# A change to a kernel

A Trainium2 kernel in Tile for eight cores. Each change is traced through the code before it is run; then its result is given, and at the end why.

## The inputs

From the reference program:

~~~python
kernel_name = 'mk_recurrent_d1_jaxref_r8_fd75f4'
~~~

The reference program's inputs, by name, type and shape, before any split over the cores:

~~~text
L0_attn_hidden: bfloat16 [2, 1024, 128]
L0_attn_norm1_w: bfloat16 [128]
L0_attn_norm2_w: bfloat16 [128]
L0_attn_g_wq: bfloat16 [128, 128]
L0_attn_g_kv_down: bfloat16 [128, 32]
L0_attn_g_k_up: bfloat16 [32, 32]
L0_attn_g_v_up: bfloat16 [32, 32]
L0_attn_g_wo: bfloat16 [128, 128]
L0_attn_l_wq: bfloat16 [128, 128]
L0_attn_l_wk: bfloat16 [128, 32]
L0_attn_l_wv: bfloat16 [128, 32]
L0_attn_l_wo: bfloat16 [128, 128]
L0_ffn_router_weight: bfloat16 [8, 128]
L0_ffn_router_bias: bfloat16 [8]
L0_ffn_gate_up_proj: bfloat16 [8, 512, 128]
L0_ffn_gate_up_proj_bias: bfloat16 [8, 512]
L0_ffn_down_proj: bfloat16 [8, 128, 256]
L0_ffn_down_proj_bias: bfloat16 [8, 128]
~~~

## The kernel

This version passes the check below.

~~~python
import numpy as np
import ml_dtypes
import concourse.bass as bass
from concourse import mybir
F32 = mybir.dt.float32
I32 = mybir.dt.int32
BF = mybir.dt.bfloat16
AF = mybir.ActivationFunctionType
ALU = mybir.AluOpType
AX = mybir.AxisListType
CORES = ("core_a", "core_b", "hbm")
G4 = ("core_b", "hbm")
GROUPS = [list(range(8))]
def input_shard_spec():
    return {
        "L0_attn_hidden": ("core_a", None, None),
        "L0_attn_g_wq": (None, G4),
        "L0_attn_g_k_up": (None, G4),
        "L0_attn_g_v_up": (None, G4),
        "L0_ffn_gate_up_proj": (CORES, None, None),
        "L0_ffn_gate_up_proj_bias": (CORES, None),
        "L0_ffn_down_proj": (CORES, None, None),
    }
def _rope_table(pos, base):
    inv = 1.0 / base ** (np.arange(0, 8, 2, dtype=np.float32) / np.float32(8))
    ang = pos[:, None].astype(np.float32) * inv[None, :].astype(np.float32)
    c, s = np.cos(ang), np.sin(ang)
    C = np.repeat(c, 2, axis=1)
    S = np.stack([-s, s], axis=-1).reshape(len(pos), 8)
    return np.stack([C, S], axis=1).astype(np.float32)
def _tables():
    g = _rope_table(np.arange(1024), 1000000.0).reshape(8, 128, 2, 8).transpose(1, 0, 2, 3)
    l = _rope_table(np.arange(288), 10000.0).reshape(3, 96, 2, 8).transpose(1, 0, 2, 3)
    cons = np.zeros((128, 176), np.float32)
    cons[:, :128] = g.reshape(128, 128)
    cons[:96, 128:] = l.reshape(96, 48)
    per = np.zeros((8, 128, 336), ml_dtypes.bfloat16)
    flags = np.zeros((8, 128, 8), np.float32)
    for c in range(8):
        b, j = divmod(c, 4)
        flags[c, :, 4 * b:4 * b + 4] = 1.0
        for kt, (q0, w) in enumerate(QW):
            kk = 96 * kt + np.arange(96)[:, None]
            qq = q0 + np.arange(w)[None, :]
            d = qq - kk
            m = (d >= 0) & (d < 32)
            if j == 0:
                m &= kk >= 32
            per[c, :96, QOFF[kt]:QOFF[kt] + w] = m
    per[:, :, 320:336] = flags.view(ml_dtypes.bfloat16)
    return cons, per
QW = ((32, 96), (96, 128), (192, 96))
QOFF = (0, 96, 224)
SCALE = float(1 / np.sqrt(8))
PMAX = float(7.0 * (1.0 + np.tanh(0.851 * 7.0)))
LATE = 5
def kernel(tc, ins, outs):
    nc = tc.nc
    cons_np, per_np = _tables()
    dr = dict(cons=nc.inline_tensor(cons_np, name="ropec"), per=nc.inline_tensor(per_np, name="percore"))
    with tc.sbuf_pool(name="sb", bufs=1) as sb, tc.sbuf_pool(name="wk", bufs=2) as wk, \
            tc.psum_pool(name="ps", bufs=1) as ps:
        aw = sb.tile([128, 8, 768], BF, name="aw")
        got = sb.tile([32, 8, 288], BF, name="got")
        ao = sb.tile([128, 2, 8, 128], BF, name="ao")
        with tc.manual_schedule():
            with tc.collective(replica_groups=GROUPS, shared_outs=[aw[:], got[:], ao[:, 0], ao[:, 1]], sems=4) as cc:
                _body(tc, nc, ins, outs[0], dr, sb, wk, ps, cc, aw, got, ao)
def _body(tc, nc, ins, out, dr, sb, wk, ps, cc, aw, got, ao):
    V, A, T, P = nc.vector, nc.scalar, nc.tensor, nc.gpsimd
    x = ins["L0_attn_hidden"][0]
    r_w, r_a, r_o0, r_o1 = cc.sems
    def S_(dt=F32, n=1024):
        return ps.tile([128, n], dt, name="s", tag="s", bufs=2)
    def F_(dt=F32, n=512):
        return ps.tile([128, n], dt, name="f", tag="f", bufs=3)
    def tl(shape, dt, name):
        return sb.tile(shape, dt, name=name)
    def fill(eng, ap, val):
        two = np.array([val, val], ml_dtypes.bfloat16).view(np.float32)[0]
        eng.memset(ap.bitcast(F32), float(two))
    xa = tl([128, 8, 128], BF, "xa")
    xr = x.rearrange("(t p) d -> p t d", p=128)
    n1 = tl([128, 1], BF, "n1")
    wg = tl([128, 64], BF, "wg")
    kvu = tl([32, 16], BF, "kvu")
    cons = tl([128, 176], F32, "cons")
    nc.sync.dma_start(out=xa[:, 0:4], in_=xr[:, 0:4])
    nc.scalar.dma_start(out=n1[:], in_=ins["L0_attn_norm1_w"][:].unsqueeze(1))
    nc.sync.dma_start(out=wg[:, 32:64], in_=ins["L0_attn_g_kv_down"][:, :])
    nc.scalar.dma_start(out=wg[:, 0:32], in_=ins["L0_attn_g_wq"][:, :])
    nc.sync.dma_start(out=kvu[:, 0:8], in_=ins["L0_attn_g_k_up"][:, :])
    nc.scalar.dma_start(out=kvu[:, 8:16], in_=ins["L0_attn_g_v_up"][:, :])
    nc.sync.dma_start(out=xa[:, 4:8], in_=xr[:, 4:8])
    nc.sync.dma_start(out=cons[:], in_=dr["cons"][:, :])
    tabg = cons[:, 0:128].rearrange("p (t c d) -> p t c d", t=8, c=2)
    tabl = cons[0:96, 128:176].rearrange("p (t c d) -> p t c d", t=3, c=2)
    we = tl([128, 4, 128], BF, "we")
    wd = tl([128, 256], BF, "wd")
    gub = tl([128, 4], BF, "gub")
    nc.sync.dma_start(out=we[:], in_=ins["L0_ffn_gate_up_proj"][0].rearrange("(c p) d -> p c d", p=128))
    nc.sync.dma_start(out=gub[:], in_=ins["L0_ffn_gate_up_proj_bias"][0].rearrange("(c p) -> p c", p=128))
    nc.sync.dma_start(out=wd[:], in_=ins["L0_ffn_down_proj"][0])
    pid = nc.sync.partition_id()
    j = pid % 4
    xf = tl([128, 2, 128], BF, "xf")
    nc.sync.dma_start(out=xf[:], in_=x[bass.ds(j * 256, 256), :].rearrange("(t p) d -> p t d", p=128))
    xh = tl([32, 128], BF, "xh")
    nc.sync.dma_start(out=xh[:], in_=x[bass.ds((j * 256 + 992) % 1024, 32), :])
    rw = tl([8, 128], BF, "rw")
    nc.sync.dma_start(out=rw[:], in_=ins["L0_ffn_router_weight"][:, :])
    rb = tl([1, 8], BF, "rb")
    nc.sync.dma_start(out=rb[:], in_=ins["L0_ffn_router_bias"][:].unsqueeze(0))
    db = tl([8, 128], BF, "db")
    nc.sync.dma_start(out=db[:], in_=ins["L0_ffn_down_proj_bias"][:, :])
    per = tl([128, 336], BF, "per")
    nc.sync.dma_start(out=per[:], in_=dr["per"][bass.ds(pid, 1)].rearrange("o p f -> p (o f)"))
    flg = per[0:32, 320:336].bitcast(F32)
    wo4 = tl([32, 4, 128], BF, "wo4")
    nc.sync.dma_start(out=wo4[:], in_=ins["L0_attn_g_wo"].rearrange("(g p) d -> p g d", p=32))
    n2 = tl([128, 1], BF, "n2")
    nc.sync.dma_start(out=n2[:], in_=ins["L0_attn_norm2_w"][:].unsqueeze(1))
    wl = tl([128, 192], BF, "wl")
    nc.sync.dma_start(out=wl[:, 0:128], in_=ins["L0_attn_l_wq"][:, :])
    nc.sync.dma_start(out=wl[:, 128:160], in_=ins["L0_attn_l_wk"][:, :])
    nc.sync.dma_start(out=wl[:, 160:192], in_=ins["L0_attn_l_wv"][:, :])
    wo2 = tl([128, 128], BF, "wo2")
    nc.sync.dma_start(out=wo2[:], in_=ins["L0_attn_l_wo"][:, :])
    onec = tl([128, 1], BF, "onec")
    V.memset(onec[:], 1.0)
    scr = tl([128, 2], F32, "scr")
    A.activation(scr[:, 0:1], onec[:], AF.Sqrt)
    wm = tl([128, 512], BF, "wm")
    fill(V, wm[:], 0.0)
    eye = tl([128, 128], BF, "eye")
    fill(P, eye[:], 0.0)
    P.affine_select(out=eye[:], in_=eye[:], compare_op=ALU.not_equal, fill=1.0, base=0,
                    pattern=[[-1, 128]], channel_multiplier=1)
    cen = tl([128, 128], BF, "cen")
    V.tensor_scalar(cen[:], eye[:], -1.0 / 128, None, op0=ALU.add)
    zq = tl([128, 8, 4, 32], BF, "zq")
    zk = tl([128, 8, 4, 32], BF, "zk")
    va = tl([128, 8, 16], BF, "va")
    fill(V, zq[:].rearrange("p t h d -> p (t h d)"), 0.0)
    fill(V, zk[:].rearrange("p t h d -> p (t h d)"), 0.0)
    fill(P, va[:].rearrange("p t d -> p (t d)"), 1.0)
    cm = tl([128, 128], BF, "cm")
    fill(P, cm[:], 0.0)
    P.affine_select(out=cm[:], in_=cm[:], compare_op=ALU.is_ge, fill=-30000.0, base=0,
                    pattern=[[1, 128]], channel_multiplier=-1)
    kz = tl([128, 4, 1024], BF, "kz")
    eyef = tl([128, 128], F32, "eyef")
    P.tensor_copy(eyef[:], eye[:])
    one = tl([1, 128], BF, "one")
    P.memset(one[:], 1.0)
    mine = tl([32, 8, 288], BF, "mine")
    P.memset(mine[:, :, 0:32], 0.0)
    w2 = tl([128, 352], BF, "w2")
    n2f = tl([128, 1], F32, "n2f")
    wo8 = tl([32, 8, 128], BF, "wo8")
    zl = tl([96, 3, 4, 4, 32], BF, "zl")
    zlk = tl([96, 3, 4, 32], BF, "zlk")
    vl = tl([96, 3, 4, 160], BF, "vl")
    ol = tl([96, 160], BF, "ol")
    vl40 = vl[:].rearrange("p t g (i s) -> p t g i s", s=40)
    ol40 = ol[:].rearrange("p (i s) -> p i s", s=40)
    fill(P, zl[:].rearrange("p t i g d -> p (t i g d)"), 0.0)
    fill(P, zlk[:].rearrange("p t g d -> p (t g d)"), 0.0)
    fill(P, ol[:], 0.0)
    P.memset(ol40[:, :, 0:8], 1.0)
    fill(P, vl[:].rearrange("p t g c -> p (t g c)"), 0.0)
    acc = ps.tile([128, 512], F32, name="acc")
    def warm(n, w=512):
        for _ in range(n):
            T.matmul(acc[:, 0:w], lhsT=wm[:, 0:128], rhs=wm[:, 0:w], start=True, stop=True)
    def newton(y, u, p, n):
        it = wk.tile([128, 64], I32, name="rs_i")[0:p, 0:n]
        t1 = wk.tile([128, 64], F32, name="rs_t")[0:p, 0:n]
        V.tensor_single_scalar(it, u.bitcast(I32), 1, op=ALU.arith_shift_right)
        yield
        V.tensor_scalar(it, it, -1.0, float(0x5F3759DF), op0=ALU.mult, op1=ALU.add)
        yield
        y0 = it.bitcast(F32)
        for k in range(2):
            V.tensor_tensor(t1, y0, y0, op=ALU.mult)
            yield
            V.scalar_tensor_tensor(t1, t1, -0.5, u, op0=ALU.mult, op1=ALU.mult)
            yield
            V.scalar_tensor_tensor(y, t1, 1.5, y0, op0=ALU.add, op1=ALU.mult)
            yield
            y0 = y
    warm(4)
    mn = tl([128, 128], BF, "mn")
    V.tensor_scalar(mn[:], cen[:], n1[:], None, op0=ALU.mult)
    pw = F_()
    T.matmul(pw[0:32, 64:192], lhsT=wg[:, 32:64], rhs=mn[:], start=True, stop=True)
    T.matmul(pw[:, 0:32], lhsT=mn[:], rhs=wg[:, 0:32], start=True, stop=True)
    kdT = tl([32, 128], BF, "kdT")
    A.copy(kdT[:], pw[0:32, 64:192])
    w1 = tl([128, 88], BF, "w1")
    xT = tl([128, 1024], BF, "xT")
    qT = tl([128, 1024], BF, "qT")
    kT = tl([128, 1024], BF, "kT")
    st = tl([128, 11, 6], F32, "st")
    mv = tl([128, 11, 2], F32, "mv")
    uu = tl([128, 8, 6], F32, "uu")
    t5 = tl([128, 8], F32, "t5")
    rr = tl([128, 8, 6], F32, "rr")
    uo = tl([128, 3], F32, "uo")
    ro = tl([128, 3], F32, "ro")
    nm = tl([128, 3], F32, "nm")
    P.memset(uo[:], 1.0)
    sq = tl([128, 8, 40], F32, "sq")
    ra = tl([128, 8, 40], F32, "ra")
    rb_ = tl([128, 8, 40], F32, "rb_")
    ms = tl([128, 8, 5], F32, "ms")
    H = (slice(0, 4), slice(4, 8))
    qk4 = lambda ap: ap.rearrange("p t (h d) -> p t h d", d=8)
    tb = lambda hf, c: tabg[:, H[hf], c].unsqueeze(2).to_broadcast([128, 4, 5, 8])
    def xt_front(hf):
        p = F_(BF, 1024)
        for t in range(4):
            T.transpose(p[:, t * 128:(t + 1) * 128], xa[:, 4 * hf + t], eye[:])
        return p
    def stats(hf):
        for t in range(4 * hf, 4 * hf + 4):
            V.bn_stats(st[:, t], xa[:, t])
        for t in range(4 * hf, 4 * hf + 4):
            V.bn_aggr(mv[:, t], st[:, t])
    ppv = [S_()[:, 0:512].rearrange("p (t c) -> p t c", t=4) for _ in range(2)]
    def proj(hf):
        for t in range(4):
            T.matmul(ppv[hf][:, t, 0:88], lhsT=xT[:, (4 * hf + t) * 128:(4 * hf + t + 1) * 128], rhs=w1[:],
                     start=True, stop=True)
        A.activation(sq[:, H[hf]], ppv[hf][:, :, 0:40], AF.Square)
    p0 = xt_front(0)
    A.copy(xT[:, 0:512], p0[:, 0:512])
    stats(0)
    T.matmul(pw[:, 32:48], lhsT=kdT[:], rhs=kvu[:], start=True, stop=True)
    sw_in = pw[:, 0:40].rearrange("p (c two) -> p c two", two=2)
    sw_out = w1[:, 40:80].rearrange("p (c two) -> p c two", two=2)
    V.tensor_copy(sw_out[:, :, 0], sw_in[:, :, 1])
    V.tensor_copy(sw_out[:, :, 1], sw_in[:, :, 0])
    V.tensor_copy(w1[:, 0:40], pw[:, 0:40])
    V.tensor_copy(w1[:, 80:88], pw[:, 40:48])
    proj(0)
    p1 = xt_front(1)
    A.copy(xT[:, 512:1024], p1[:, 0:512])
    stats(1)
    proj(1)
    wc = tl([128, 4, 128], BF, "wc")
    P.tensor_tensor(wc[:], we[:], we[:, :, 0:1].to_broadcast([128, 4, 128]), op=ALU.subtract)
    P.tensor_copy(wc[:, 0:2, 0:1], gub[:, 0:2].unsqueeze(2))
    P.tensor_scalar(wc[:, 2:4, 0:1], gub[:, 2:4].unsqueeze(2), 1.0, None, op0=ALU.add)
    fill(P, kz[:].rearrange("p h n -> p (h n)"), 0.0)
    mw = tl([128, 768], BF, "mw")
    pe = F_(BF, 1024)
    for c in range(2):
        T.transpose(pe[:, 512 + c * 128:512 + (c + 1) * 128], wd[:, c * 128:(c + 1) * 128], eye[:])
    for c in range(4):
        T.transpose(pe[:, c * 128:(c + 1) * 128], wc[:, c], eye[:])
    V.tensor_reduce(ms[:, H[0]], qk4(sq[:, H[0]]), axis=AX.X, op=ALU.add)
    V.tensor_tensor(qk4(ra[:, H[0]]), qk4(ppv[0][:, :, 0:40]), tb(0, 0), op=ALU.mult)
    V.tensor_scalar(uu[:, :, 5], mv[:, 0:8, 1], 1.0 + 1e-6, 1e-11, op0=ALU.mult, op1=ALU.add)
    V.tensor_reduce(ms[:, H[1]], qk4(sq[:, H[1]]), axis=AX.X, op=ALU.add)
    V.tensor_scalar(t5[:], uu[:, :, 5], 1e-6, None, op0=ALU.mult)
    V.tensor_tensor(qk4(rb_[:, H[0]]), qk4(ppv[0][:, :, 40:80]), tb(0, 1), op=ALU.mult)
    V.scalar_tensor_tensor(uu[:, :, 0:5], ms[:], 0.125, t5[:].unsqueeze(2).to_broadcast([128, 8, 5]),
                           op0=ALU.mult, op1=ALU.add)
    P.tensor_tensor(ra[:, H[0]], ra[:, H[0]], rb_[:, H[0]], op=ALU.add)
    A.activation(rr[:], uu[:], AF.Sqrt)
    A.activation(scr[:, 1:2], onec[:], AF.Exp)
    A.copy(mw[:], pe[:, 0:768])
    inc_w = cc.remote_dma_broadcast_einops(aw[:], mw[:], remote_sem=r_w, repeat="R p f -> S p R f")
    V.tensor_tensor(qk4(ra[:, H[1]]), qk4(ppv[1][:, :, 0:40]), tb(1, 0), op=ALU.mult)
    rf = rr[:].rearrange("p t c -> p (t c)")
    V.reciprocal(rf, rf)
    def norm_k(hf):
        V.tensor_tensor(zk[:, H[hf], :, 0:8], ra[:, H[hf], 32:40].unsqueeze(2).to_broadcast([128, 4, 4, 8]),
                        rr[:, H[hf], 4:5].unsqueeze(3).to_broadcast([128, 4, 4, 8]), op=ALU.mult)
    def norm_q(hf, eng=V):
        eng.tensor_tensor(zq[:, H[hf], :, 0:8], qk4(ra[:, H[hf]])[:, :, 0:4],
                          rr[:, H[hf], 0:4].unsqueeze(3).to_broadcast([128, 4, 4, 8]), op=ALU.mult)
    def norm_v(hf):
        V.tensor_tensor(va[:, H[hf], 0:8], ppv[hf][:, :, 80:88],
                        rr[:, H[hf], 5:6].to_broadcast([128, 4, 8]), op=ALU.mult)
    def turn(hf, z):
        pk = F_(BF, 1024)
        for t in range(4):
            T.transpose(pk[:, t * 128:(t + 1) * 128], z[:, 4 * hf + t].rearrange("p h d -> p (h d)"), eye[:])
        return pk
    norm_k(0)
    pk = turn(0, zk)
    norm_q(0)
    pq = turn(0, zq)
    A.copy(kT[:, 0:512], pk[:, 0:512])
    norm_v(0)
    for t in range(2):
        V.bn_stats(st[:, 8 + t], xf[:, t])
    V.bn_stats(st[0:32, 10], xh[:])
    V.tensor_copy(qT[:, 0:512], pq[:, 0:512])
    V.tensor_tensor(qk4(rb_[:, H[1]]), qk4(ppv[1][:, :, 40:80]), tb(1, 1), op=ALU.mult)
    norm_v(1)
    V.tensor_tensor(ra[:, H[1]], ra[:, H[1]], rb_[:, H[1]], op=ALU.add)
    norm_k(1)
    norm_q(1)
    xn = tl([128, 3, 128], F32, "xn")
    for t in range(2):
        V.bn_aggr(mv[:, 8 + t], st[:, 8 + t])
    V.bn_aggr(mv[0:32, 10], st[0:32, 10])
    V.tensor_scalar(uo[:, 0:2], mv[:, 8:10, 1], 1e-5, None, op0=ALU.add)
    V.tensor_scalar(uo[0:32, 2:3], mv[0:32, 10:11, 1], 1e-5, None, op0=ALU.add)
    for _ in newton(ro[:], uo[:], 128, 3):
        pass
    for t in range(2):
        V.tensor_scalar(xn[:, t], xf[:, t], mv[:, 8 + t, 0:1], ro[:, t:t + 1],
                        op0=ALU.subtract, op1=ALU.mult)
    V.tensor_scalar(xn[0:32, 2], xh[:], mv[0:32, 10, 0:1], ro[0:32, 2:3], op0=ALU.subtract, op1=ALU.mult)
    def prep1():
        pk, pq = turn(1, zk), turn(1, zq)
        yield
        V.tensor_copy(kT[:, 512:1024], pk[:, 0:512])
        V.tensor_copy(qT[:, 512:1024], pq[:, 0:512])
        for h in range(4):
            nc.sync.dma_start(out=kz[32 * h:32 * h + 32, h], in_=kT[32 * h:32 * h + 32, :])
        yield
    xnT = tl([128, 288], BF, "xnT")
    xnF = tl([128, 256], BF, "xnF")
    xnTf = tl([128, 288], F32, "xnTf")
    rwT = tl([128, 8], F32, "rwT")
    top = tl([128, 2, 8], F32, "top")
    cw = tl([128, 2, 8], F32, "cw")
    ew = tl([128, 2, 8], F32, "ew")
    nmx = tl([128, 2], F32, "nmx")
    ssum = tl([128, 2], F32, "ssum")
    cwh = tl([128, 2, 8], F32, "cwh")
    cwb = tl([128, 2, 8], BF, "cwb")
    cT = tl([8, 256], BF, "cT")
    y = tl([128, 2, 128], F32, "y")
    hT = tl([128, 8, 2, 256], BF, "hT")
    gg = tl([128, 2, 128], F32, "gg")
    def own():
        prw = F_(BF, 1024)
        T.transpose(prw[:, 0:8], rw[:], eye[0:8, 0:8])
        pxn = F_()
        T.transpose(pxn[:, 0:32], xn[0:32, 2], eyef[0:32, 0:32])
        for t in range(2):
            T.transpose(pxn[:, 32 + t * 128:160 + t * 128], xn[:, t], eyef[:])
        yield
        V.tensor_copy(rwT[:], prw[:, 0:8])
        V.tensor_copy(xnTf[:], pxn[:, 0:288])
        V.tensor_copy(xnF[:], xnTf[:, 32:288])
        P.memset(xnF[0:1, :], 1.0)
        P.tensor_copy(xnT[:], xnTf[:])
        yield
        plg = F_()
        for t in range(2):
            T.matmul(plg[:, t * 8:t * 8 + 8], lhsT=xnTf[:, 32 + t * 128:160 + t * 128], rhs=rwT[:],
                     start=True, stop=False)
            T.matmul(plg[:, t * 8:t * 8 + 8], lhsT=one[0:1, :], rhs=rb[:], start=False, stop=True)
        for t in range(2):
            V.max(top[:, t], plg[:, t * 8:t * 8 + 8])
        P.tensor_scalar(nmx[:], top[:, :, 0], -1.0, None, op0=ALU.mult)
        yield
        for t in range(2):
            A.activation(ew[:, t], plg[:, t * 8:t * 8 + 8], AF.Exp, bias=nmx[:, t:t + 1])
        yield
        for t in range(2):
            V.scalar_tensor_tensor(cw[:, t], plg[:, t * 8:t * 8 + 8], top[:, t, 3:4], ew[:, t],
                                   op0=ALU.is_ge, op1=ALU.mult)
        V.tensor_reduce(ssum[:], cw[:], axis=AX.X, op=ALU.add)
        V.reciprocal(ssum[:], ssum[:])
        V.tensor_tensor(cwb[:], cw[:], ssum[:].unsqueeze(2).to_broadcast([128, 2, 8]), op=ALU.mult)
        V.tensor_scalar(ssum[:], ssum[:], 0.5, None, op0=ALU.mult)
        V.tensor_tensor(cwh[:], cw[:], ssum[:].unsqueeze(2).to_broadcast([128, 2, 8]), op=ALU.mult)
        yield
        pct = F_(BF, 1024)
        for t in range(2):
            T.transpose(pct[0:8, t * 128:(t + 1) * 128], cwb[:, t], eye[:])
        V.tensor_copy(cT[:], pct[0:8, 0:256])
        yield
        py = F_()
        for t in range(2):
            T.matmul(py[:, t * 128:(t + 1) * 128], lhsT=cT[:, t * 128:(t + 1) * 128], rhs=db[:],
                     start=True, stop=True)
        V.tensor_copy(y[:], py[:, 0:256].rearrange("p (t d) -> p t d", t=2))
        yield
    def ffn():
        cc.wait_inc(r_w, inc_w, acquire=[aw[:]])
        pg, pu, po, th, uc, wide = {}, {}, {}, {}, {}, {}
        def st_a(e, dst, o):
            if e < LATE or e == 7:
                dst[e] = F_()
            else:
                if o == 256:
                    wide[e] = S_()
                dst[e] = wide[e][:, 2 * o:2 * o + 512]
            for c in range(2):
                T.matmul(dst[e][:, c * 256:(c + 1) * 256], lhsT=aw[:, e, o + c * 128:o + (c + 1) * 128],
                         rhs=xnF[:], start=True, stop=True)
        def st_b(e):
            th[e] = wk.tile([128, 512], BF, name="th")
            A.activation(th[e][:], pg[e][:], AF.Tanh, scale=0.851)
            uc[e] = wk.tile([128, 512], BF, name="uc")
            if e < LATE:
                V.tensor_scalar(uc[e][:], pu[e][:], 8.0, -6.0, op0=ALU.min, op1=ALU.max)
            else:
                A.copy(uc[e][:], pu[e][:])
                V.tensor_scalar(uc[e][:], uc[e][:], 8.0, -6.0, op0=ALU.min, op1=ALU.max)
        def st_c(e):
            g = wk.tile([128, 512], BF, name="gm")
            V.scalar_tensor_tensor(g[:], th[e][:], 1.0, pg[e][:], op0=ALU.add, op1=ALU.mult)
            V.tensor_scalar(g[:], g[:], PMAX, None, op0=ALU.min)
            (P if e < LATE else V).tensor_tensor(hT[:, e].rearrange("p c n -> p (c n)"), g[:], uc[e][:], op=ALU.mult)
        def st_d(e):
            po[e] = F_()
            for t in range(2):
                for c in range(2):
                    T.matmul(po[e][:, t * 128:(t + 1) * 128], lhsT=hT[:, e, c, t * 128:(t + 1) * 128],
                             rhs=aw[:, e, 512 + c * 128:512 + (c + 1) * 128], start=(c == 0), stop=(c == 1))
        def st_e(e):
            if e < LATE - 2:
                for t in range(2):
                    V.scalar_tensor_tensor(y[:, t], po[e][:, t * 128:(t + 1) * 128], cwh[:, t, e:e + 1], y[:, t],
                                           op0=ALU.mult, op1=ALU.add)
                return
            yt = wk.tile([128, 2, 128], F32, name="yt")
            for t in range(2):
                A.activation(yt[:, t], po[e][:, t * 128:(t + 1) * 128], AF.Copy, scale=cwh[:, t, e:e + 1])
            P.tensor_tensor(y[:], y[:], yt[:], op=ALU.add)
        for e in range(LATE):
            st_a(e, pu, 256)
            if e > 1:
                st_e(e - 2)
            yield
            st_a(e, pg, 0)
            yield
            st_b(e)
            if e > 0:
                st_d(e - 1)
            yield
            st_c(e)
            yield
        yield "late"
        for e in (LATE, LATE + 1):
            st_a(e, pu, 256)
            st_a(e, pg, 0)
        for k in range(LATE, 10):
            if k < 8:
                st_b(k)
            st_e(k - 2)
            if k < 8:
                st_c(k)
            if k == LATE + 1:
                st_a(7, pu, 256)
                st_a(7, pg, 0)
            if k < 9:
                st_d(k - 1)
            yield
        thy = tl([128, 2, 128], F32, "thy")
        A.activation(thy[:], y[:], AF.Tanh, scale=0.5)
        V.scalar_tensor_tensor(gg[:], thy[:], 1.0, y[:], op0=ALU.add, op1=ALU.mult)
        P.tensor_scalar(gg[:], gg[:], 0.5, None, op0=ALU.mult)
    def local_weights():
        P.tensor_copy(n2f[:], n2[:])
        P.tensor_scalar(w2[:, 0:160], wl[:, 0:160], n2f[:], None, op0=ALU.mult)
        P.tensor_scalar(w2[:, 320:352], wl[:, 160:192], n2f[:], None, op0=ALU.mult)
        w2i = w2[:, 0:160].rearrange("p (c two) -> p c two", two=2)
        w2s = w2[:, 160:320].rearrange("p (c two) -> p c two", two=2)
        yield
        P.tensor_copy(w2s[:, :, 0], w2i[:, :, 1])
        P.tensor_copy(w2s[:, :, 1], w2i[:, :, 0])
        yield
        for b in range(2):
            P.tensor_tensor(wo8[:, 4 * b:4 * b + 4], wo4[:],
                            flg[:, 4 * b:4 * b + 4].unsqueeze(2).to_broadcast([32, 4, 128]), op=ALU.mult)
            yield
    accv = acc[:, 0:288].rearrange("p (q h c) -> p q h c", q=8, h=4)
    att = tl([128, 8, 4, 8], BF, "att")
    rden = tl([128, 8, 4], F32, "rden")
    def score(qc, kb, hp):
        off = max(0, kb * 128 - qc * 512)
        w = 512 - off
        qs = qc * 512 + off
        sc = S_()
        scv = sc[:].rearrange("p (h c) -> p h c", h=2)
        diag = kb >= 4 * qc
        for i in range(2):
            h = 2 * hp + i
            rows = slice(32 * h, 32 * h + 32) if qc == 0 else slice(0, 128)
            kk = kT if qc == 0 else kz[:, h]
            T.matmul(scv[:, i, 0:w], lhsT=kk[rows, kb * 128:(kb + 1) * 128], rhs=qT[rows, qs:qs + w],
                     start=True, stop=not diag)
        if diag:
            for i in range(2):
                T.matmul(scv[:, i, 0:128], lhsT=eye[:], rhs=cm[:], start=False, stop=True)
        pt = wk.tile([128, 2, 512], BF, name="pt", bufs=5)
        A.activation(pt[:, :, 0:w], scv[:, :, 0:w], AF.Exp, scale=SCALE)
        return off, w, pt
    def close(jj):
        qs = slice(2 * jj, 2 * jj + 2)
        V.reciprocal(rden[:, qs], accv[:, qs, :, 8])
        V.tensor_tensor(att[:, qs], accv[:, qs, :, 0:8], rden[:, qs].unsqueeze(3).to_broadcast([128, 2, 4, 8]),
                        op=ALU.mult)
        yield
        pt = F_(BF, 1024)
        for t in range(2):
            T.transpose(pt[0:32, t * 128:(t + 1) * 128], att[:, 2 * jj + t].rearrange("p h d -> p (h d)"), eye[:])
        yield
        V.tensor_copy(mine[:, jj, 32:288], pt[0:32, 0:256])
        if jj < 3:
            V.tensor_copy(mine[:, jj + 1, 0:32], pt[0:32, 224:256])
        P.tensor_copy(mine[:, 4 + jj, 32:288], mine[:, jj, 32:288])
        if jj < 3:
            P.tensor_copy(mine[:, jj + 5, 0:32], mine[:, jj + 1, 0:32])
        yield
    g_p1, g_own, g_ffn, g_lw = prep1(), own(), ffn(), local_weights()
    steps = [(qc, kb, hp) for qc in range(2) for kb in range(4 * qc + 4) for hp in range(2)]
    plan = {0: [g_p1], 1: [g_p1], 2: [], 3: [g_own], 4: [g_own], 5: [g_own, g_lw]}
    for si in range(6, 24):
        plan[si] = [g_own, g_ffn, g_lw] if si < 10 else [g_own, g_ffn]
    done = {}
    nxt = 0
    late = False
    for si, (qc, kb, hp) in enumerate(steps):
        while nxt < len(steps) and nxt <= si + 2:
            done[nxt] = score(*steps[nxt])
            nxt += 1
        off, w, pt = done.pop(si)
        for i in range(2):
            h = 2 * hp + i
            for q in reversed(range(off // 128, 4)):
                qt = 4 * qc + q
                T.matmul(accv[:, qt, h], lhsT=pt[:, i, q * 128 - off:(q + 1) * 128 - off], rhs=va[:, kb, 0:9],
                         start=(si == 0 and i == 0 and q == 3), stop=(kb == qt), skip_group_check=True)
        for g in plan[si]:
            if g is g_ffn:
                if not late:
                    late = next(g) == "late"
            else:
                next(g, None)
        if hp == 1 and kb >= 4 * qc and kb % 2 == 1:
            g = close(kb // 2)
            for d in range(1, 4):
                plan.setdefault(si + d, []).insert(0, g)
    for si in range(24, 27):
        for g in plan.get(si, []):
            next(g, None)
    inc_a = cc.remote_dma_broadcast_einops(got[:], mine[:], remote_sem=r_a, rearrange="R p S f -> S p R f")
    for _ in g_lw:
        pass
    while not late:
        late = next(g_ffn) == "late"
    next(g_ffn)
    px = F_()
    T.matmul(px[:, 0:288], lhsT=eye[:], rhs=xnT[:], start=True, stop=False)
    cc.wait_inc(r_a, inc_a, acquire=[got[:]])
    for r in range(8):
        T.matmul(px[:, 0:288], lhsT=wo8[:, r], rhs=got[:, r], start=False, stop=(r == 7))
    x1T = tl([128, 288], BF, "x1T")
    V.tensor_copy(x1T[:], px[:, 0:288])
    x1q = tl([128, 288], BF, "x1q")
    V.tensor_tensor(x1q[:], x1T[:], x1T[:], op=ALU.mult)
    next(g_ffn)
    pa, pb = S_(), S_()
    pl = [pa[0:96, 0:512], pa[0:96, 512:1024], pb[0:96, 0:512]]
    for t in range(3):
        T.matmul(pl[t][:, 0:352], lhsT=x1T[:, t * 96:(t + 1) * 96], rhs=w2[:], start=True, stop=True)
    for t in range(3):
        T.matmul(pl[t][:, 352:353], lhsT=x1q[:, t * 96:(t + 1) * 96], rhs=onec[:], start=True, stop=True)
    sql = tl([96, 3, 160], F32, "sql")
    rl = tl([96, 3, 160], F32, "rl")
    rl2 = tl([96, 3, 160], F32, "rl2")
    ul = tl([96, 3, 21], F32, "ul")
    rrl = tl([96, 3, 21], F32, "rrl")
    msl = tl([96, 3, 20], F32, "msl")
    tl1 = tl([96, 3, 1], F32, "tl1")
    pv2 = pa[0:96].rearrange("p (t c) -> p t c", t=2)
    parts = ((slice(0, 2), pv2), (slice(2, 3), pb[0:96, 0:512].unsqueeze(1)))
    h8 = lambda ap: ap.rearrange("p t (h d) -> p t h d", d=8)
    for ts, pv in parts:
        A.activation(sql[:, ts], pv[:, :, 0:160], AF.Square)
    rope = []
    for ts, pv in parts:
        nt = ts.stop - ts.start
        tb = lambda c, ts=ts, nt=nt: tabl[:, ts, c].unsqueeze(2).to_broadcast([96, nt, 20, 8])
        rope.append(lambda ts=ts, pv=pv, tb=tb: V.tensor_tensor(h8(rl[:, ts]), h8(pv[:, :, 0:160]), tb(0), op=ALU.mult))
        rope.append(lambda ts=ts, pv=pv, tb=tb: V.tensor_tensor(h8(rl2[:, ts]), h8(pv[:, :, 160:320]), tb(1), op=ALU.mult))
    rope.append(lambda: V.tensor_tensor(rl[:], rl[:], rl2[:], op=ALU.add))
    for ts, pv in parts:
        V.tensor_scalar(ul[:, ts, 20:21], pv[:, :, 352:353], 1.0 / 128, 1e-6, op0=ALU.mult, op1=ALU.add)
    rope[0]()
    V.tensor_scalar(tl1[:], ul[:, :, 20:21], 1e-6, None, op0=ALU.mult)
    V.tensor_reduce(msl[:], h8(sql[:]), axis=AX.X, op=ALU.add)
    next(g_ffn)
    V.scalar_tensor_tensor(ul[:, :, 0:20], msl[:], 0.125, tl1[:].to_broadcast([96, 3, 20]),
                           op0=ALU.mult, op1=ALU.add)
    fill_in = rope[1:]
    for _ in newton(rrl[:].rearrange("p t c -> p (t c)"), ul[:].rearrange("p t c -> p (t c)"), 96, 63):
        if fill_in:
            fill_in.pop(0)()
    next(g_ffn)
    V.tensor_tensor(zlk[:, :, :, 0:8], rl[:, :, 128:160].rearrange("p t (g d) -> p t g d", g=4),
                    rrl[:, :, 16:20].unsqueeze(3).to_broadcast([96, 3, 4, 8]), op=ALU.mult)
    pk = F_(BF, 1024)
    for t in range(3):
        T.transpose(pk[:, t * 96:(t + 1) * 96], zlk[:, t].rearrange("p g d -> p (g d)"), eye[0:96, 0:96])
    klT = tl([128, 288], BF, "klT")
    A.copy(klT[:], pk[:, 0:288])
    for t in range(3):
        V.tensor_tensor(zl[:, t, :, :, 0:8].rearrange("p i g d -> p g i d"),
                        rl[:, t, 0:128].rearrange("p (g i d) -> p g i d", g=4, i=4),
                        rrl[:, t, 0:16].rearrange("p (g i) -> p g i", g=4).unsqueeze(3)
                        .to_broadcast([96, 4, 4, 8]), op=ALU.mult)
    pq = [F_(BF, 1024), F_(BF, 1024)]
    qlT = tl([128, 4, 288], BF, "qlT")
    for t in range(3):
        for i in range(4):
            o = (i % 2) * 288 + t * 96
            T.transpose(pq[i // 2][:, o:o + 96], zl[:, t, i].rearrange("p g d -> p (g d)"), eye[0:96, 0:96])
    vln = tl([96, 3, 32], BF, "vln")
    A.copy(qlT[:, 2:4].rearrange("p i n -> p (i n)"), pq[1][:, 0:576])
    V.tensor_copy(qlT[:, 0:2].rearrange("p i n -> p (i n)"), pq[0][:, 0:576])
    for t in range(3):
        V.tensor_scalar(vln[:, t], pl[t][:, 320:352], rrl[:, t, 20:21], None, op0=ALU.mult)
    P.tensor_copy(vl40[:, :, :, :, 0:8],
                  vln[:].rearrange("p t (g d) -> p t g d", g=4).unsqueeze(3).to_broadcast([96, 3, 4, 4, 8]))
    num, den = acc, F_()
    lsteps = [(kt, gh) for kt in range(3) for gh in range(2)]
    def lscore(kt, gh):
        q0, w = QW[kt]
        sc = S_()
        scv = sc[0:96].rearrange("p (g i c) -> p g i c", g=2, i=4)
        for i in range(4):
            for g2 in range(2):
                g = gh * 2 + g2
                T.matmul(scv[:, g2, i, 0:w], lhsT=klT[32 * g:32 * g + 32, kt * 96:(kt + 1) * 96],
                         rhs=qlT[32 * g:32 * g + 32, i, q0:q0 + w], start=True, stop=True)
        pt = wk.tile([96, 2, 4, 128], BF, name="ptl", bufs=5)
        A.activation(pt[:, :, :, 0:w], scv[:, :, :, 0:w], AF.Exp, scale=SCALE)
        mb = per[0:96, QOFF[kt]:QOFF[kt] + w].unsqueeze(1).unsqueeze(1).to_broadcast([96, 2, 4, w])
        V.tensor_tensor(pt[:, :, :, 0:w], pt[:, :, :, 0:w], mb, op=ALU.mult)
        return pt
    rdl = tl([128, 256], F32, "rdl")
    o2 = tl([128, 256], BF, "o2")
    fin = tl([128, 2, 128], F32, "fin")
    mo = tl([128, 2, 128], BF, "mo")
    incs = [None, None]
    def pv(kt, both):
        q0, w = QW[kt]
        for i in range(4):
            first = kt == 0 and i == 0
            last = kt == 2 and i == 3
            for dst, wt in ((num, lambda g: vl[:, kt, g, 32 * i:32 * i + 32]), (den, lambda g: ol[:, 32 * i:32 * i + 32])):
                for g in range(4):
                    T.matmul(dst[32 * g:32 * g + 32, q0 - 32:q0 - 32 + w], lhsT=wt(g),
                             rhs=both[g // 2][:, g % 2, i, 0:w], start=first, stop=last, skip_group_check=True)
    def divide(lo, hi):
        V.reciprocal(rdl[:, lo:hi], den[:, lo:hi])
        V.tensor_tensor(o2[:, lo:hi], num[:, lo:hi], rdl[:, lo:hi], op=ALU.mult)
    def finish(t, sem):
        pf = F_()
        T.matmul(pf[:, 0:128], lhsT=x1T[:, 32 + t * 128:160 + t * 128], rhs=eye[:], start=True, stop=False)
        T.matmul(pf[:, 0:128], lhsT=o2[:, t * 128:(t + 1) * 128], rhs=wo2[:], start=False, stop=True)
        V.tensor_tensor(fin[:, t], pf[:, 0:128], gg[:, t], op=ALU.mult)
        V.tensor_tensor(mo[:, t], fin[:, t], xf[:, t], op=ALU.add)
        incs[t] = cc.remote_dma_broadcast_einops(ao[:, t], mo[:, t], remote_sem=sem, repeat="R p f -> S p R f")
    a0, a1 = lscore(0, 0), lscore(0, 1)
    b0, b1 = lscore(1, 0), lscore(1, 1)
    for _ in g_ffn:
        pass
    pv(0, (a0, a1))
    c0, c1 = lscore(2, 0), lscore(2, 1)
    pv(1, (b0, b1))
    divide(0, 128)
    finish(0, r_o0)
    pv(2, (c0, c1))
    divide(128, 256)
    finish(1, r_o1)
    for t, sem in ((0, r_o0), (1, r_o1)):
        cc.wait_inc(sem, incs[t], acquire=[ao[:, t]])
        for b in range(2):
            (nc.sync if b == 0 else nc.scalar).dma_start(
                out=out[b].rearrange("(j t p) d -> p t j d", j=4, t=2)[:, t], in_=ao[:, t, 4 * b:4 * b + 4])
~~~

## The check

Each version is built for the chip and then run in the instruction-level simulator with its race detector on. The run must end, and the outputs must be finite and agree with the reference within bounds. A version can fail by a data race, a semaphore race, a deadlock, NaN or inf, wrong values, a read of memory that it has not written, or a refusal by the build. The simulator fills memory that was never written with NaN and refuses most reads of bytes that still belong to an earlier tile. Tile gives a tile its slot at its first write; tiles of one tag take their slots in the order in which the code first writes them, while other ready work may be reordered; a deadlock over slots is found when the kernel is built.

## Change 1, to the kernel above

~~~diff
--- before.py
+++ after.py
@@ -54,6 +54,8 @@
 SCALE = float(1 / np.sqrt(8))
 PMAX = float(7.0 * (1.0 + np.tanh(0.851 * 7.0)))
 LATE = 5
+BOUND_G = 1.0
+BOUND_L = 1.0
 def kernel(tc, ins, outs):
     nc = tc.nc
     cons_np, per_np = _tables()
@@ -275,6 +277,17 @@
     V.tensor_tensor(qk4(ra[:, H[1]]), qk4(ppv[1][:, :, 0:40]), tb(1, 0), op=ALU.mult)
     rf = rr[:].rearrange("p t c -> p (t c)")
     V.reciprocal(rf, rf)
+    okg = tl([128, 8, 5], F32, "okg")
+    okb = tl([128, 40], BF, "okb")
+    flag = tl([1, 2], F32, "flag")
+    flagi = tl([1, 2], I32, "flagi")
+    P.tensor_tensor(okg[:], rr[:, :, 0:5], rr[:, :, 0:5], op=ALU.mult)
+    P.tensor_tensor(okg[:], okg[:], ms[:], op=ALU.mult)
+    def count(ok, p, n, k):
+        pc = F_()
+        T.matmul(pc[0:1, 0:n], lhsT=onec[0:p], rhs=ok, start=True, stop=True)
+        V.tensor_reduce(flag[:, k:k + 1], pc[0:1, 0:n], axis=AX.X, op=ALU.add)
+        V.tensor_copy(flagi[:, k:k + 1], flag[:, k:k + 1])
     def norm_k(hf):
         V.tensor_tensor(zk[:, H[hf], :, 0:8], ra[:, H[hf], 32:40].unsqueeze(2).to_broadcast([128, 4, 4, 8]),
                         rr[:, H[hf], 4:5].unsqueeze(3).to_broadcast([128, 4, 4, 8]), op=ALU.mult)
@@ -360,6 +373,7 @@
             T.matmul(plg[:, t * 8:t * 8 + 8], lhsT=one[0:1, :], rhs=rb[:], start=False, stop=True)
         for t in range(2):
             V.max(top[:, t], plg[:, t * 8:t * 8 + 8])
+        V.tensor_single_scalar(okb[:], okg[:].rearrange("p t c -> p (t c)"), BOUND_G, op=ALU.is_le)
         P.tensor_scalar(nmx[:], top[:, :, 0], -1.0, None, op0=ALU.mult)
         yield
         for t in range(2):
@@ -384,6 +398,7 @@
             T.matmul(py[:, t * 128:(t + 1) * 128], lhsT=cT[:, t * 128:(t + 1) * 128], rhs=db[:],
                      start=True, stop=True)
         V.tensor_copy(y[:], py[:, 0:256].rearrange("p (t d) -> p t d", t=2))
+        count(okb[:], 128, 40, 0)
         yield
     def ffn():
         cc.wait_inc(r_w, inc_w, acquire=[aw[:]])
@@ -546,6 +561,9 @@
     for si in range(24, 27):
         for g in plan.get(si, []):
             next(g, None)
+    fg = nc.values_load(flagi[0:1, 0:1], min_val=0, max_val=128 * 40)
+    with tc.If(fg < 128 * 40):
+        _safe_global(V, A, T, S_, F_, tl, wk, acc, accv, qT, kT, va, cm, eye, close)
     inc_a = cc.remote_dma_broadcast_einops(got[:], mine[:], remote_sem=r_a, rearrange="R p S f -> S p R f")
     for _ in g_lw:
         pass
@@ -682,3 +700,33 @@
         for b in range(2):
             (nc.sync if b == 0 else nc.scalar).dma_start(
                 out=out[b].rearrange("(j t p) d -> p t j d", j=4, t=2)[:, t], in_=ao[:, t, 4 * b:4 * b + 4])
+def _safe_global(V, A, T, S_, F_, tl, wk, acc, accv, qT, kT, va, cm, eye, close):
+    mx = tl([128, 1], F32, "sg_mx")
+    first = True
+    for t in range(8):
+        nk = (t + 1) * 128
+        for h in range(4):
+            rows = slice(32 * h, 32 * h + 32)
+            sc = S_()
+            for c in range(0, nk, 512):
+                w = min(512, nk - c)
+                last = c + w == nk
+                T.matmul(sc[:, c:c + w], lhsT=qT[rows, t * 128:(t + 1) * 128], rhs=kT[rows, c:c + w],
+                         start=True, stop=not last)
+            T.matmul(sc[:, nk - 128:nk], lhsT=cm[:], rhs=eye[:], start=False, stop=True)
+            V.reduce_max(mx[:], sc[:, 0:nk], axis=AX.X)
+            V.tensor_scalar(mx[:], mx[:], -SCALE, None, op0=ALU.mult)
+            pr = wk.tile([128, 1024], BF, name="sg_p", bufs=1)
+            A.activation(pr[:, 0:nk], sc[:, 0:nk], AF.Exp, bias=mx[:], scale=SCALE)
+            pT = F_(BF, 1024)
+            for kb in range(t + 1):
+                T.transpose(pT[:, kb * 128:(kb + 1) * 128], pr[:, kb * 128:(kb + 1) * 128], eye[:])
+            ps = wk.tile([128, 1024], BF, name="sg_t", bufs=1)
+            V.tensor_copy(ps[:, 0:nk], pT[:, 0:nk])
+            for kb in range(t + 1):
+                T.matmul(accv[:, t, h], lhsT=ps[:, kb * 128:(kb + 1) * 128], rhs=va[:, kb, 0:9],
+                         start=first, stop=(kb == t), skip_group_check=True)
+                first = False
+    for jj in range(4):
+        for _ in close(jj):
+            pass
~~~

### Trace

**Step 1. The diff, hunk by hunk.**
- Constants: `BOUND_G = 1.0` and `BOUND_L = 1.0`; only the first is used.
- After `V.reciprocal(rf, rf)`: SBUF tiles `okg`, `okb`, `flag`, `flagi`; two GpSimd multiplies; helper `count`, which takes one `F_()` tile (tag "f", 3 slots of one bank).
- `own()`, third segment: a Vector compare writes `okb`.
- `own()`, last segment: `count(okb[:], 128, 40, 0)`.
- After the tail loop: a register load of `flagi[0:1, 0:1]` and an `If` around `_safe_global`.
- `_safe_global`: redoes global attention through tags "s" (2 slots of two banks), "f", new `wk` tags `sg_p` and `sg_t`, `acc`, and `close`.

**Step 2. Operands of the flag chain.**
`okg` is [128,8,5]; `rr[:, :, 0:5]` and `ms` have the same shape, all SBUF fp32, so GpSimd may read them. `rr` is complete after the reciprocal on V, and `ms` has both halves reduced before `uu`. `okb` is [128,40] bf16 from a [128,40] view. The matmul takes `onec[0:128]` [128,1] bf16 and `okb`, giving `pc[0:1, 0:40]`. V reduces that to `flag[:, 0:1]` and casts it to int32. Only column 0 is loaded, so the unwritten column 1 is never read. The count is at most 5120, exact in fp32.

**Step 3. Is the branch taken?**
`uu` is 0.125·`ms` + t5, and `rr` is 1/sqrt of it. So `okg` = ms/(0.125·ms + t5), just under 8 for ordinary inputs where t5 is small. Compared `is_le` 1.0, nearly every entry gives 0. The count falls well below 5120, `fg < 128 * 40` holds, and the block runs. Correctness therefore rests on `_safe_global` itself.

**Step 4. Does `pc` find an "f" slot?**
`own` segments run at si 3 to 9, so the seventh, with `py` and `count`, is at si 9. `close(1)` is created at si 7 and placed first at 8, 9 and 10; at si 9 it allocates its `pt`, read at si 10. `ffn` starts at si 6: pu[0] at 6, pg[0] at 7, `st_b(0)` at 8, `st_c(0)` at 9, after `own`.

Live at si 9 before `pc`: pg[0], `close`'s `pt`, and `py`. That is all three slots. Could `pc` wait on pg[0], whose last reader comes later on V than `pc`'s reduce? A strict rotation might do so, but a rotation would already have put `py` on such a slot: from si 5 the order is pt, plg, pu[0], pg[0], pct, pt, py, and `py` would land on pg[0]'s. Allocation is from the free slots. `py` is freed by `V.tensor_copy(y[:], ...)`, which stands before `count` in V's order. T waits for that copy and V's reduce waits for T; there is no cycle.

**Step 5. Which slots are held at the `If`?**
`g_ffn` is stepped at si 6 to 23, 18 times. Each expert takes four steps, so sixteen finish experts 0 to 3; the last two are pu[4] (with `st_e(2)` reading po[2]) and pg[4]. po[3] is made only on step 19. So two "f" slots stay occupied across the block and one is free; `close(3)`'s `pt` was copied at si 26.

Inside, each head takes one `pT`, read by `V.tensor_copy(ps[:, 0:nk], pT[:, 0:nk])`, before the next head's transposes. Each `close` takes one `pt` and copies it. One slot suffices. For "s", every score tile has been consumed by its exp, and `wide` is not yet made; two slots alternate by head.

**Step 6. The loops by hand.**
t=0, h=0: nk=128; one matmul of 128 columns, start, no stop. Then `lhsT=cm, rhs=eye` adds cm transposed: entry [q,k] = cm[k,q], and cm is 0 where column ≥ partition, that is query ≥ key. The mask is turned the right way.

t=3: w=512 with `last` true; the mask lands on 384:512 of the same bank, whose bits the first matmul set, so it adds.

t=4: nk=640; c=0 fills bank 0 with stop; c=512, w=128 starts bank 1, and the mask lands on 512:640. The `first_mm` of bank 1 does not touch bank 0, as the zero region is one bank (the Trainium skill, "PSUM — Partial Sum Buffer").

t=7: nk=1024, two banks full, mask on 896:1024. Eight transposes of 128 bf16 fill exactly 2 KiB of `pT`. All are unit-step, even length.

**Step 7. Numerics.**
`mx` becomes −SCALE·max, then exp(SCALE·s + mx) ≤ 1; masked entries go to exp of about −10600, that is 0. Every row has its diagonal, so the denominator is at least about 1. `qT` and `kT` hold data on 8 of each 32 rows and zeros on the rest, from `zq` and `zk`, for all 1024 columns. `va` column 8 is 1.0. The result is the same softmax as the main path.

**Step 8. Accumulation in `acc`.**
Does `start=first` harm other groups? It is true only for t=0, h=0, kb=0, which clears all bits of the bank; the old sums there have been read by `close(3)`. Each later (t,h) column group has clear bits, so kb=0 overwrites and kb≥1 adds. Columns are disjoint, 9 per (t,h), 288 in all. That holds.

**Step 9. Orders between engines.**
V's `reduce_max` and A's exp read the same two banks of `sc`; A needs `mx`, which V scales after the reduce, so they are ordered. V rewriting `mx` must wait for A's exp, and `pr` and `ps` with one buffer wait for their readers; Tile emits those waits. Row tiles: the 32-row score matmul and the 128-row mask matmul share a bank. The danger is different row tiles running together; the mask uses all row groups, overlapping the first, and matmuls start and complete in program order (the Trainium skill, "TensorE: Matmul & The Clock Gate"). Different heads use different slots, and reuse waits for the readers.

**Step 10. The outputs and the branch.**
`close` rewrites `att`, `rden` and `mine`; `mine[:, jj+1, 0:32]` repeats the earlier halo layout, and columns 0:32 of slots 0 and 4 keep their zeros. The broadcast of `mine` is written after the block, so it depends on those writes. No remote semaphore is touched inside, so cores need not agree on the branch. New SBUF is about 4.5 KiB per partition, with ample room. How the builder treats an `If` inside a manual schedule and a collective is not in the printed lines.

**Step 11. Weighing.**
No fault was found. The riskiest new access is the `pc` tile at si 9, with all "f" slots held; `V.tensor_copy(y[:], ...)` standing before `count` closes it. Next come the two "f" tiles live across the block, closed by the single-slot use inside. The remaining doubt is the conditional within the manual schedule. The forecast is a pass, through the taken branch.

Verdict before the run: it passes the check (chance of passing: 69 in 100).

### Result

The version deadlocked.

~~~text
concourse.bass_interp.DeadlockException: Deadlock detected!
Tile f_864 (needed by I-855, BassTileConditionalBlock from kernel.py::565) is waiting for a slot of tag 'f' (without tag= or offset=, a tile's tag is its name) of pool 'ps' (bufs=3); only 2 of that tag's slots are held (by f_824, f_831), but this control-flow block can't start until as many are free as its body uses.
If the tiles on a line above must be live at the same time, raise bufs= for their tag or give some of them another tag.
Core 0, ins I-1515, InstRemoteDMABroadcastHostgenTriggerAnt from kernel.py::567 deadlocked waiting for instruction I-1498, InstTensorCopy from kernel.py::530 to complete in instruction I-1515
Core 0, ins I-1515, InstRemoteDMABroadcastHostgenTriggerAnt from kernel.py::567 deadlocked waiting for instruction I-1495, InstTensorCopy from kernel.py::525 to complete in instruction I-1515
Core 0, ins I-1515, InstRemoteDMABroadcastHostgenTriggerAnt from kernel.py::567 deadlocked waiting for instruction I-1514, InstTensorCopy from kernel.py::528 to complete in instruction I-1515
Core 0, ins I-1515, InstRemoteDMABroadcastHostgenTriggerAnt from kernel.py::567 deadlocked waiting for instruction I-1489, InstTensorCopy from kernel.py::530 to complete in instruction I-1515
Core 0, ins I-1515, InstRemoteDMABroadcastHostgenTriggerAnt from kernel.py::567 deadlocked waiting for instruction I-1486, InstTensorCopy from kernel.py::525 to complete in instruction I-1515
Core 0, ins I-1515, InstRemoteDMABroadcastHostgenTriggerAnt from kernel.py::567 deadlocked waiting for instruction I-1505, InstTensorCopy from kernel.py::527 to complete in instruction I-1515
Core 0, ins I-1515, InstRemoteDMABroadcastHostgenTriggerAnt from kernel.py::567 deadlocked waiting for instruction I-1496, InstTensorCopy from kernel.py::527 to complete in instruction I-1515
Core 0, ins I-1515, InstRemoteDMABroadcastHostgenTriggerAnt from kernel.py::567 deadlocked waiting for instruction
~~~

## Trying a fix

The message says that the `If` at line 565 waits for a slot of tag 'f' although only f_824 and f_831 of its three are held: the block may start only when as many are free as its body uses. By then `g_ffn` has run 18 steps, so the two held are likely pu[4] and pg[4], whose readers are written after the block. The body draws 'f' tiles for every `pT` and every `close`; step 5 counted one live at a time. The line 567 broadcast waits on the body's copies; the printout is cut. PSUM is full: 'f' three banks, 's' four, `acc` one. Let the body ask 'f' for nothing. Delaying `g_ffn` would leave po[2] held. Both 's' slots are free here, so `pT` and the body's `close` take 's'.

~~~diff
--- before.py
+++ after.py
@@ -513,5 +513,5 @@
         A.activation(pt[:, :, 0:w], scv[:, :, 0:w], AF.Exp, scale=SCALE)
         return off, w, pt
-    def close(jj):
+    def close(jj, mk=F_):
         qs = slice(2 * jj, 2 * jj + 2)
         V.reciprocal(rden[:, qs], accv[:, qs, :, 8])
@@ -519,5 +519,5 @@
                         op=ALU.mult)
         yield
-        pt = F_(BF, 1024)
+        pt = mk(BF, 1024)
         for t in range(2):
             T.transpose(pt[0:32, t * 128:(t + 1) * 128], att[:, 2 * jj + t].rearrange("p h d -> p (h d)"), eye[:])
@@ -719,5 +719,5 @@
             pr = wk.tile([128, 1024], BF, name="sg_p", bufs=1)
             A.activation(pr[:, 0:nk], sc[:, 0:nk], AF.Exp, bias=mx[:], scale=SCALE)
-            pT = F_(BF, 1024)
+            pT = S_(BF, 1024)
             for kb in range(t + 1):
                 T.transpose(pT[:, kb * 128:(kb + 1) * 128], pr[:, kb * 128:(kb + 1) * 128], eye[:])
@@ -729,4 +729,4 @@
                 first = False
     for jj in range(4):
-        for _ in close(jj):
+        for _ in close(jj, S_):
             pass
~~~

The body then asks 'f' for no slot, so pu[4] and pg[4] may stay live across it. It asks 's' for two, both free once the last exp of the main loop has read its scores. Inside, `sc` and `pT` alternate: the next `sc` needs only the earlier exp. A `pT` of 2 KiB fits a 4 KiB slot. The remaining risk is a second fault inside the conditional, hidden until now by the refusal to start. Chance of passing: 77 in 100.

The patched version passed the check.

The pass shows that the block starts once its body asks for no "f" tile. That cures the fault for the check; the patched version was not run on a chip. The outputs agree with the reference, but the result does not print whether the branch was taken. Inside the block `sc` and `pT` now share the two "s" slots. The main path's `close` still uses `F_`.

## Why change 1 failed

The deciding rule comes from the message: slots for the whole body are needed at entry. One "f" slot was free. The message gives no demand figure, but it must exceed one. The readers of the two held tiles, `st_b(4)` and `st_c(4)`, come only from `while not late:`, after the block, so it waited for slots whose release lay behind it.

Before the change nothing stood between those tiles and their readers as one unit: each `close` took one slot when its transposes came, and three sufficed.

On a chip. The build stops while the instructions are being ordered, so no program exists and nothing reaches a chip.

The trace in hindsight. Step 5 went wrong. It counted the two held slots correctly, then closed with "One slot suffices", as if the body were straight-line code taking slots one tile at a time. An `If` body is scheduled as one discrete unit, so its demand had to be compared with the free slots at entry. The printed code showed enough to raise the question: 36 "f" requests inside `with tc.If(fg < 128 * 40):`, from eight query tiles by four heads and four `close` calls, with one slot free. The number of requests is not itself the demand: the patched body makes 68 requests of "s", which has two slots, and passes.

Step 10 set the conditional aside as outside the printed lines, though it was the deciding place. Step 11 kept it as the remaining doubt but ranked `pc` at si 9 as riskiest; the message blames the block, not `pc`. Its claim that the two live "f" tiles are closed by the single-slot use inside repeats step 5's error. Of the steps that bear on the patched version, 4 and 6 to 8 hold. Step 3's claim that the branch is taken does not matter to a build failure. The pass showed no second fault.

To carry over. When a conditional block is put in the middle of a pipelined kernel, list the tiles of each tag that are live across it with readers after it, and check that the slots left free at entry cover the new tiles of that tag that the whole body takes, up to the tag's slot count, not just its tile-by-tile peak.
